# Transformer layer: causal attention, mixture of experts and state-space block

A Trainium2 kernel in raw Bass, and a series of changes to it. Each change is traced through the code, then its result is given.

Attention runs over 16 units, each a pair of heads of one batch entry, with operands split into high and low parts. The tensor engine puts projections, key transposes, scores (S) and maximum scores (M) into three two-bank PSUM ring tensors in the order of `ring_uses`, and `pair_free` waits for the reader of the use three places earlier. The scalar engine raises `exp_done`, the vector engine takes row maxima and scales outputs, and GPSIMD builds the masks and adds up probabilities. Each mixture runs 36 steps over four 512-token groups; `agenda` sorts the norm, routing and weight pieces by time and then by `ORDER`, and each engine issues its pieces between steps. Semaphores order the engines throughout.

## The inputs

The reference program's inputs, by name, type and shape:

~~~text
L0_attn_a_x: float32 [2, 1024, 128]
L0_attn_a_W_qk: float32 [128, 2048]
L0_attn_a_W_out: float32 [1024, 128]
L0_attn_b_W_in: float32 [128, 512]
L0_attn_b_b_in: float32 [512]
L0_attn_b_conv_w: float32 [256, 3]
L0_attn_b_conv_b: float32 [256]
L0_attn_b_W_dt: float32 [256, 64]
L0_attn_b_b_dt: float32 [64]
L0_attn_b_W_B: float32 [256, 64]
L0_attn_b_b_B: float32 [64]
L0_attn_b_W_C: float32 [256, 64]
L0_attn_b_b_C: float32 [64]
L0_attn_b_W_si: float32 [64, 256]
L0_attn_b_b_si: float32 [256]
L0_attn_b_D: float32 [256]
L0_attn_b_W_out: float32 [256, 128]
L0_attn_b_b_out: float32 [128]
L0_ffn_gate_w: float32 [128, 16]
L0_ffn_gate_b: float32 [16]
L0_ffn_shared_wg: float32 [128, 64]
L0_ffn_shared_wu: float32 [128, 64]
L0_ffn_shared_wd: float32 [64, 128]
L0_ffn_experts_wg: float32 [16, 128, 64]
L0_ffn_experts_wu: float32 [16, 128, 64]
L0_ffn_experts_wd: float32 [16, 64, 128]
~~~

## The kernel

This version passes the check below. Parts that the changes do not touch are left out, as marked.

~~~python
from contextlib import ExitStack
import concourse.bass as bass
from concourse import mybir
FP32 = mybir.dt.float32
F32R = mybir.dt.float32r
BF16 = mybir.dt.bfloat16
I32 = mybir.dt.int32
ALU = mybir.AluOpType
ACT = mybir.ActivationFunctionType
AX = mybir.AxisListType
P = 128
BATCH, SEQ, D = 2, 1024, 128
TOKENS = BATCH * SEQ
TILES = TOKENS // P
BANK = 512
GROUPS = TOKENS // BANK
PER = BANK // P
EPS = 1e-5
HEADS, DH = 16, 64
PAIRS = HEADS // 2
QT = SEQ // P
BETA = DH ** -0.5
MASKED = -3.0e38
EXPERTS, INTER = 16, 64
STEPS = EXPERTS // 2 + 1
INNER, STATE, TAPS = 256, 64, 3
def wait(eng, sem, value):
    if not isinstance(value, int) or value > 0:
        eng.wait_ge(sem, value)
def bcast(ap, n):
    return ap.unsqueeze(2).to_broadcast([ap.shape[0], ap.shape[1], n])
class Scope:
    def __init__(self, nc, tag):
        self.nc, self.tag, self.stack = nc, tag, ExitStack()
    def __enter__(self):
        self.stack.__enter__()
        return self
    def __exit__(self, *a):
        return self.stack.__exit__(*a)
    def sb(self, name, shape, dt=FP32):
        return self.stack.enter_context(self.nc.sbuf_tensor(f"{self.tag}_{name}", shape, dt))
    def ps(self, name, n=1):
        banks = [self.stack.enter_context(self.nc.psum_tensor(f"{self.tag}_{name}{i}", [P, BANK], FP32))
                 for i in range(n)]
        return banks if n > 1 else banks[0]
    def sem(self, name):
        return self.stack.enter_context(self.nc.semaphore(f"{self.tag}_{name}"))
# ... lines 48 to 56 left out
def scale_rows(dve, out, x, moments, rstd, done):
    for t in range(x.shape[1]):
        last = dve.tensor_scalar(out[:, t, :], x[:, t, :], moments[:, t, 0:1], rstd[:, t:t + 1], ALU.subtract, ALU.mult)
    last.then_inc(done, 1)
def layernorm_transposed(nc, s, k, load, banks, xn, sync_first, vector_first, gpsimd_work):
    EARLY = GROUPS // BATCH
# ... lines 63 to 69 left out
    inverted = s.sem("inverted")
    transposed, high, low = s.sem("transposed"), s.sem("high"), s.sem("low")
    def grp(t, n):
        return t[:, n * PER:(n + 1) * PER, :]
    def cols(t, n):
        return t[:, n * PER:(n + 1) * PER]
    def norm(eng, n):
        eng.wait_ge(inverted, n + 1)
        scale_rows(eng, grp(xn, n), grp(k.x, n), grp(moments, n), cols(rstd, n), normed)
    def turn(pe, n):
        pe.wait_ge(normed, n + 1)
        for j in range(PER):
            last = pe.transpose(tp[n % EARLY][:, j * P:(j + 1) * P], xn[:, n * PER + j, :], k.ident[:, :])
        last.then_inc(transposed, 1)
    def high_part(act, n):
        act.wait_ge(transposed, n + 1)
        act.activation(k.xhi[:, n * BANK:(n + 1) * BANK], tp[n % EARLY][:, :], ACT.Copy).then_inc(high, 1)
    def low_part(dve, n):
        dve.wait_ge(high, n + 1)
        c = slice(n * BANK, (n + 1) * BANK)
        dve.tensor_tensor(k.xlo[:, c], tp[n % EARLY][:, :], k.xhi[:, c].bitcast(FP32), ALU.subtract).then_inc(low, 1)
    with nc.Block() as block:
        @block.sync
        def _(sp):
            load(sp, x_loaded)
            sync_first(sp)
        @block.gpsimd
        def _(pool):
            gpsimd_work(pool)
# ... lines 99 to 101 left out
            def statistics(n):
                dve.wait_ge(x_loaded[n], 16)
                count[0] = row_statistics(dve, grp(stats, n), grp(moments, n), grp(k.x, n), small, count[0], varied)
            def invert(n):
                dve.wait_ge(rooted, n + 1)
                dve.reciprocal(cols(rstd, n), cols(sd, n)).then_inc(inverted, 1)
# ... lines 108 to 120 left out
        def _(act):
            act.wait_ge(k.ident_made, 2)
            for n in range(GROUPS):
                act.wait_ge(varied, n + 1)
                act.activation(cols(sd, n), grp(moments, n)[:, :, 1], ACT.Sqrt, bias=k.eps[:, :]).then_inc(rooted, 1)
            for n in range(EARLY):
                high_part(act, n)
        @block.tensor
        def _(pe):
            for n in range(EARLY):
                turn(pe, n)
    def later(piece):
        def issue(eng):
            for n in range(EARLY, GROUPS):
                piece(eng, n)
        return issue
    return later(norm), later(turn), later(high_part), later(low_part), low
HALF = QT // 2
UNITS = PAIRS * BATCH
SLOTS = [[(0, 0, 4)], [(1, 1, 4), (3, 3, 4)], [(2, 2, 4), (6, 6, 8)], [(0, 4, 8)], [(1, 4, 8)], [(2, 4, 8)],
         [(3, 4, 8)], [(4, 4, 8)], [(5, 5, 8), (7, 7, 8)]]
NSLOT = len(SLOTS)
MAX_FILLS = [[(0, 0, 1, 0), (1, 0, 2, P)], [(3, 0, 4, 0)], [(2, 0, 3, 0)], [(4, 0, 4, 0)], [(5, 0, 4, 0)],
             [(6, 4, 7, 0)], [(6, 0, 4, 0)], [(7, 0, 4, 0)], [(4, 4, 5, 0), (5, 4, 6, P)], [(7, 4, 8, 0)]]
NMAX = len(MAX_FILLS)
BURSTS = [[(0, 0), (1, 0), (2, 0), (1, 1)], [(3, 0), (2, 1)], [(4, 0)], [(5, 0), (6, 0)], [(7, 0), (8, 0), (8, 1)]]
NBURST = len(BURSTS)
ROUNDS = [[("S", 0)], [("S", 1), ("M", 0), ("S", 2), ("M", 1)], [("S", 3), ("M", 2), ("S", 4), ("M", 3), ("M", 4)],
          [("S", 5), ("M", 5), ("S", 6), ("M", 6), ("M", 7)], [("M", 8), ("S", 7), ("M", 9), ("S", 8)]]
FIRST_OF_HALF = {0: 0, 1: 1}
BURST_OF = [max(r for r, b in enumerate(BURSTS) if any(s == slot for s, _ in b)) for slot in range(NSLOT)]
SUM_NEEDS = [1, 0, 1, 2, 4, 2, 5, 6, 7, 8, 8]
NSUM = len(SUM_NEEDS)
HALF_SUMS = [4, NSUM]
SUMMED_AT = [1, 2, 5, 4, 4, 6, 7, 8, 10]
def ring_uses():
    uses = [("K", 0, 0), ("Q", 0, 0), ("T", 0, 0)] + [("M", 0, m) for m in range(NMAX)] + [("K", 1, 0)]
    for unit in range(UNITS):
        more = unit + 1 < UNITS
        for r, row in enumerate(ROUNDS):
            if r == 0 and more:
                uses.append(("T", unit + 1, 0))
            uses += [(what, unit if what == "S" else unit + 1, n) for what, n in row if what == "S" or more]
            if r == 0 and more:
                uses.append(("Q", unit + 1, 0))
            if r == NBURST - 1 and unit + 2 < UNITS:
                uses.append(("K", unit + 2, 0))
    return uses
def attention(nc, k, w_qk, load_x, load_w_out):
    uses = ring_uses()
    number = {use: i for i, use in enumerate(uses)}
    with Scope(nc, "at") as s:
        def two(name, dt=F32R):
            return [s.sb(f"{name}{u}", [P, SEQ], dt) for u in range(2)]
        qh, ql, kh, kl, m_rows = two("qh"), two("ql"), two("kh"), two("kl"), two("m_rows")
        probs = s.sb("probs", [P, 2, NSLOT * BANK])
        sums = k.x[:, :, :].rearrange("p t d -> p (t d)").rearrange("p (l q) -> p l q", l=2)
# ... lines 178 to 187 left out
        ones = s.sb("ones", [P, DH])
        eye2, mask2 = s.sb("eye2", [P, 2, P], BF16), s.sb("mask2", [P, 2, P], BF16)
        after_query = s.sb("after_query", [P, BANK])
        ring = [s.stack.enter_context(nc.psum_tensor(f"at_ring{i}", [P, 2, BANK], FP32)) for i in range(3)]
        out_ps, misc = s.ps("out"), s.ps("misc")
        consts, cleared = s.sem("consts"), s.sem("cleared")
        w_loaded, w_split = s.sem("w_loaded"), s.sem("w_split")
        proj_ready, hi_done, kt_done = s.sem("proj_ready"), s.sem("hi_done"), s.sem("kt_done")
        k_low, q_low = s.sem("k_low"), s.sem("q_low")
        knat_ps_ready, knat_done = s.sem("knat_ps_ready"), s.sem("knat_done")
        max_ready, max_taken, row_max_done = s.sem("max_ready"), s.sem("max_taken"), s.sem("row_max_done")
        rows_ps_ready, rows_done = s.sem("rows_ps_ready"), s.sem("rows_done")
        scores_ready, exp_done, av_done, summed = s.sem("scores_ready"), s.sem("exp_done"), s.sem("av_done"), s.sem("summed_up")
        den_ready, ln_done, inv_done, out_used = s.sem("den_ready"), s.sem("ln_done"), s.sem("inv_done"), s.sem("out_used")
        wq_view = w_qk.rearrange("d (a c) -> d a c", a=2)
        def rows(l):
            return slice(DH * l, DH * l + DH)
        def pair(what, unit, n=0):
            return ring[number[(what, unit, n)] % 3]
        def pair_free(pe, what, unit, n=0):
            at = number[(what, unit, n)] - 3
            if at < 0:
                return
            before, u, m = uses[at]
            if before == "S":
                pe.wait_ge(exp_done, NSLOT * u + m + 1)
            if before == "M":
                pe.wait_ge(max_taken, NMAX * u + m + 1)
            if before == "K":
                pe.wait_ge(hi_done, 2 * u + 1)
            if before == "Q":
                pe.wait_ge(q_low, u + 1)
            if before == "T":
                pe.wait_ge(knat_done, u + 1)
        def at_slot(slot, seg=0):
            return slot * BANK + P * sum(b - a for _, a, b in SLOTS[slot][:seg])
        def part(slot, seg, a, b):
            at = at_slot(slot, seg) - P * SLOTS[slot][seg][1]
            return probs[:, :, at + a * P:at + b * P]
        def keys_low(eng, unit):
            eng.wait_ge(hi_done, 2 * unit + 1)
            eng.tensor_tensor(kl[unit % 2][:, :], k_t, kh[unit % 2][:, :].bitcast(FP32), ALU.subtract).then_inc(k_low, 1)
        def load_w(sp, p):
            wait(sp, w_split, 2 * p)
            sp.dma_start(w_raw[:, :, :], wq_view[:, :, p * P:(p + 1) * P]).then_inc(w_loaded, 16)
# ... lines 233 to 239 left out
        def set_up(pool):
            split_w(pool, 0)
            pool.memset(eye2[:, :, :], 0.0).then_inc(consts, 1)
            pool.memset(mask2[:, :, :], 0.0).then_inc(consts, 1)
            pool.memset(neg_pick[:, :], 0.0).then_inc(consts, 1)
            pool.memset(after_query[:, :], 0.0).then_inc(consts, 1)
            pool.wait_ge(consts, 4)
            pool.affine_select(out=after_query[:, BANK - P:BANK], in_=after_query[:, BANK - P:BANK], compare_op=ALU.is_ge,
                               fill=MASKED, base=0, pattern=[[-1, P]], channel_multiplier=1).then_inc(consts, 1)
            pool.wait_ge(consts, 5)
            for l in range(2):
                pool.affine_select(out=eye2[rows(l), :, :], in_=eye2[rows(l), :, :], compare_op=ALU.not_equal, fill=1.0,
                                   base=0, pattern=[[DH, 2], [-1, P]], channel_multiplier=1).then_inc(consts, 1)
                pool.affine_select(out=mask2[rows(l), :, :], in_=mask2[rows(l), :, :], compare_op=ALU.is_ge, fill=MASKED,
                                   base=0, pattern=[[DH, 2], [-1, P]], channel_multiplier=1).then_inc(consts, 1)
                pool.affine_select(out=neg_pick[rows(l), :], in_=neg_pick[rows(l), :], compare_op=ALU.not_equal, fill=-1.0,
                                   base=0, pattern=[[-1, QT]], channel_multiplier=1).then_inc(consts, 1)
        def clear(dve):
            dve.memset(ones_r[:, :].bitcast(FP32), 1.0).then_inc(cleared, 1)
            dve.memset(ones[:, :], 1.0).then_inc(cleared, 1)
            dve.memset(row_max[:, :, :], 0.0).then_inc(cleared, 1)
            dve.memset(half_max[:, :, :, :], MASKED).then_inc(cleared, 1)
# ... lines 262 to 265 left out
        with nc.Block() as block:
            @block.sync
            def _(sp):
                for p in range(1, PAIRS):
                    load_w(sp, p)
                sp.wait_ge(knat_ps_ready, UNITS)
                sp.wait_ge(k_low, UNITS)
                load_w_out(sp)
            @block.gpsimd
            def _(pool):
                def add_up(unit, n):
# ... lines 277 to 282 left out
                    def add(a, b, left, right):
                        return pool.tensor_tensor(sums[:, :, a * P:b * P], left, right, ALU.add)
                    def more(a, b, slot, seg):
                        return add(a, b, sums[:, :, a * P:b * P], part(slot, seg, a, b))
# ... lines 287 to 304 left out
                    elif n == 9:
                        done = more(5, 8, 8, 0)
                    else:
                        done = more(7, 8, 8, 1)
                    done.then_inc(summed, 1)
# ... lines 310 to 317 left out
            def _(act):
                def keys_high(unit):
# ... lines 320 to 324 left out
                    act.activation(k_t, bank, ACT.Copy).then_inc(kt_done, 1)
                    act.activation(kh[unit % 2][:, :], bank, ACT.Copy).then_inc(hi_done, 1)
                def queries_high(unit):
                    act.wait_ge(proj_ready, 2 * unit + 2)
                    bank = pair("Q", unit)[:, :, :].rearrange("p h c -> p (h c)")
                    act.activation(qh[unit % 2][:, :], bank, ACT.Copy).then_inc(hi_done, 1)
                def natural_keys(unit):
                    act.wait_ge(knat_ps_ready, unit + 1)
                    for l in range(2):
                        last = act.activation(k_nat[unit % 3][:, :, rows(l)],
                                              pair("T", unit)[:, l, :].rearrange("p (t c) -> p t c", t=QT), ACT.Copy)
                    last.then_inc(knat_done, 1)
# ... lines 337 to 356 left out
                for unit in range(UNITS):
                    more = unit + 1 < UNITS
                    for r, row in enumerate(ROUNDS):
                        if r == 0 and more:
                            natural_keys(unit + 1)
# ... lines 362 to 374 left out
            def _(dve):
                def queries_low(unit):
                    dve.wait_ge(hi_done, 2 * unit + 2)
                    bank = pair("Q", unit)[:, :, :].rearrange("p h c -> p (h c)")
                    dve.tensor_tensor(ql[unit % 2][:, :], bank, qh[unit % 2][:, :].bitcast(FP32), ALU.subtract)\
                       .then_inc(q_low, 1)
                def maxima(unit, m):
                    dve.wait_ge(max_ready, 2 * (NMAX * unit + m) + 2)
                    for i, a, b, at in MAX_FILLS[m]:
                        w, out = (b - a) * P, int(a > 0)
                        if b <= i:
                            last = dve.reduce_max(half_max[:, :, i, out], pair("M", unit, m)[:, :, at:at + w], AX.X)
                            continue
                        for l in range(2):
                            sums_ps = pair("M", unit, m)[:, l, at:at + w]
                            last = dve.tensor_tensor_reduce(
                                out=sums_ps, in0=sums_ps, in1=after_query[:, BANK - w:BANK],
                                scale=1.0, scalar=MASKED, op0=ALU.add, op1=ALU.max,
                                accum_out=half_max[:, l, i, out:out + 1])
                    last.then_inc(max_taken, 1)
                def join_maxima(unit):
                    dve.wait_ge(max_taken, NMAX * (unit + 1))
                    wait(dve, rows_ps_ready, 2 * unit)
                    dve.reduce_max(row_max[:, :, 0:QT], half_max[:, :, :, :], AX.X).then_inc(row_max_done, 1)
                def max_rows(unit):
                    dve.wait_ge(rows_ps_ready, 2 * unit + 2)
                    dve.tensor_tensor(m_rows[unit % 2][:, :].rearrange("r (i q) -> r i q", i=QT),
                                      misc[:, 0:P].unsqueeze(1).to_broadcast([P, QT, P]), bcast(neg_pick[:, :], P), ALU.mult)\
                       .then_inc(rows_done, 1)
                def scale_out(g, half):
                    dve.wait_ge(inv_done, 2 * g + half + 1)
                    dve.wait_ge(av_done, 2 * (NBURST * g + (NBURST if half else 1)))
                    at = (g // BATCH) * TOKENS + (g % BATCH) * SEQ + half * BANK
                    dve.tensor_tensor(k.attn_t[:, at:at + BANK], out_ps[:, :], inv[half][:, :], ALU.mult)\
                       .then_inc(out_used, 1)
                queries_low(0)
                dve.wait_ge(consts, 11)
                for m in range(NMAX):
                    if m == NMAX // 2:
                        low_rest(dve)
                    maxima(0, m)
                join_maxima(0)
                keys_low(dve, 1)
                for unit in range(UNITS):
                    more = unit + 1 < UNITS
                    for r, row in enumerate(ROUNDS):
                        if r == 0:
                            if unit == 0:
                                max_rows(0)
                            if unit:
                                scale_out(unit - 1, 0)
                            if more:
                                queries_low(unit + 1)
                        for what, m in row:
                            if what == "M" and more:
                                maxima(unit + 1, m)
                        if r == NBURST - 1:
                            if more:
                                join_maxima(unit + 1)
                            if unit:
                                scale_out(unit - 1, 1)
                            if more:
                                max_rows(unit + 1)
                            if unit + 2 < UNITS:
                                keys_low(dve, unit + 2)
                for half in range(2):
                    scale_out(UNITS - 1, half)
            @block.tensor
            def _(pe):
                def project(unit, what):
                    p, a = unit // 2, int(what == "K")
                    pe.wait_ge(w_split, 2 * p + 2)
                    pair_free(pe, what, unit)
                    for half in range(2):
                        at = (unit % BATCH) * SEQ + half * BANK
                        c, out = slice(at, at + BANK), pair(what, unit)[:, half, :]
                        pe.matmul(out, w_hi[p % 2][:, a, :], k.xhi[:, c], start=True, stop=False)
                        pe.matmul(out, w_hi[p % 2][:, a, :], k.xlo[:, c], start=False, stop=False)
                        last = pe.matmul(out, w_lo[p % 2][:, a, :], k.xhi[:, c], start=False, stop=True)
                    last.then_inc(proj_ready, 1)
                def turn_keys(unit):
                    pe.wait_ge(kt_done, unit + 1)
                    pair_free(pe, "T", unit)
                    for j in range(QT):
                        for l in range(2):
                            last = pe.transpose(pair("T", unit)[:, l, j * DH:(j + 1) * DH], k_t[rows(l), j * P:(j + 1) * P],
                                                k.ident[rows(l), rows(l)])
                    last.then_inc(knat_ps_ready, 1)
                def max_scores(unit, m):
                    u, out = unit % 2, pair("M", unit, m)
                    pe.wait_ge(hi_done, 2 * unit + 2)
                    pair_free(pe, "M", unit, m)
                    for i, a, b, at in MAX_FILLS[m]:
                        for l in range(2):
                            last = pe.matmul(out[:, l, at:at + (b - a) * P], qh[u][rows(l), i * P:(i + 1) * P],
                                             kh[u][rows(l), a * P:b * P], start=True, stop=True)
                            if (i, a, b, at) == MAX_FILLS[m][-1]:
                                last.then_inc(max_ready, 1)
                def turn_max(unit):
                    pe.wait_ge(row_max_done, unit + 1)
                    wait(pe, ln_done, 2 * unit - 1)
                    for l in range(2):
                        pe.matmul(misc[rows(l), 0:P], row_max[:, l, :], k.ident[:, :], start=True, stop=True)\
                          .then_inc(rows_ps_ready, 1)
                def scores(unit, slot):
                    u, out = unit % 2, pair("S", unit, slot)
                    if slot == 0:
                        pe.wait_ge(rows_done, unit + 1)
                        pe.wait_ge(k_low, unit + 1)
                        pe.wait_ge(q_low, unit + 1)
                    pair_free(pe, "S", unit, slot)
                    for seg, (j, a, b) in enumerate(SLOTS[slot]):
                        q, keys, o = slice(a * P, b * P), slice(j * P, (j + 1) * P), at_slot(slot, seg) - slot * BANK
                        to = [out[:, l, o:o + (b - a) * P] for l in range(2)]
                        for l in range(2):
                            pe.matmul(to[l], kh[u][rows(l), keys], qh[u][rows(l), q], start=True, stop=False)
                        for l in range(2):
                            pe.matmul(to[l], kh[u][rows(l), keys], ql[u][rows(l), q], start=False, stop=False)
                        for l in range(2):
                            pe.matmul(to[l], kl[u][rows(l), keys], qh[u][rows(l), q], start=False, stop=False)
                        for h in range(2 if a == j else 0):
                            for l in range(2):
                                pe.matmul(to[l][:, 0:P], mask2[rows(l), h, :], eye2[rows(l), h, :], start=False, stop=False)
                        for l in range(2):
                            last = pe.matmul(to[l], ones_r[rows(l), :], m_rows[u][rows(l), q], start=False, stop=True)
                            if seg + 1 == len(SLOTS[slot]):
                                last.then_inc(scores_ready, 1)
                def outputs(g, r):
# ... lines 503 to 508 left out
                    for slot, seg in BURSTS[r]:
                        j, a, b = SLOTS[slot][seg]
                        o = (a % HALF) * P
                        for l in range(2):
                            at = at_slot(slot, seg)
                            last = pe.matmul(out_ps[rows(l), o:o + (b - a) * P], k_nat[g % 3][:, j, rows(l)],
                                             probs[:, l, at:at + (b - a) * P], start=(j == 0),
                                             stop=((slot, seg) == BURSTS[r][-1] and r in (0, NBURST - 1)))
                            if (slot, seg) == BURSTS[r][-1]:
                                last.then_inc(av_done, 1)
                def denominators(g, half):
                    pe.wait_ge(summed, NSUM * g + HALF_SUMS[half])
                    if half:
                        pe.wait_ge(rows_done, min(g + 2, UNITS))
                    wait(pe, ln_done, 2 * g + half)
                    for l in range(2):
                        pe.matmul(misc[rows(l), :], ones[:, :], sums[:, l, half * BANK:(half + 1) * BANK],
                                  start=True, stop=True).then_inc(den_ready, 1)
                project(0, "K")
                project(0, "Q")
                turn_keys(0)
                pe.wait_ge(consts, 11)
                pe.wait_ge(cleared, 4)
                for m in range(NMAX):
# ... lines 533 to 537 left out
                for unit in range(UNITS + 1):
                    more = unit + 1 < UNITS
                    for r, row in enumerate(ROUNDS):
                        if r == 0 and unit < UNITS:
                            turn_max(unit)
                        if unit:
                            outputs(unit - 1, r)
                        if r == 1 and unit:
                            denominators(unit - 1, 1)
                        if unit == UNITS:
                            continue
                        if r == 3:
                            denominators(unit, 0)
                        if r == 0 and more:
                            turn_keys(unit + 1)
                        for what, n in row:
                            if what == "S":
                                scores(unit, n)
                            elif more:
                                max_scores(unit + 1, n)
                        if r == 0 and more:
                            project(unit + 1, "Q")
                        if r == NBURST - 1 and unit + 2 < UNITS:
                            project(unit + 2, "K")
RING = 2
BUFS = 3
SPREAD = 4
LAST = STEPS - 1
NSTEPS = STEPS * GROUPS
PREPARE = dict(statistics=-21, root=-17, norm=-16, residual=-15, turn=-14, high=-13,
               low=-13, logits=-10, sigmoid=-9, natural=-8, route1=-8, route2=-7, route3=-6, turn_w=-5, w_high=-5)
FINISH = dict(add_up=0, statistics=2, root=4, norm=4, turn=6, high=7, low=7)
SOURCE_TILES = [[-23, -22.8, -22.6, -22.4], [-20, -19, -18, -17], [-13, -10, -9, -8.7], [-6.4, -6.3, -6.2, -2.5]]
SOURCE_ADDED = [-22, -12.5, -8.5, -1.3]
ORDER = ["source", "add_up", "sigmoid"] + [p for p in PREPARE if p != "sigmoid"]
def agenda(pieces, with_finish, tiles=False):
    found = []
    for n in range(GROUPS):
        for piece in pieces:
            if piece == "source":
                found += [(at, piece, n, t) for t, at in enumerate(SOURCE_TILES[n])] if tiles else \
                    [(SOURCE_ADDED[n], piece, n, 0)]
            if piece in PREPARE:
                at = PREPARE[piece] + STEPS * n
                if piece == "root" and n == 1:
                    at = PREPARE["sigmoid"]
                found.append((at, piece, n, "prepare"))
            if piece in FINISH and (with_finish or piece == "add_up"):
                found.append((FINISH[piece] + STEPS * (n + 1), piece, n, "finish"))
    return sorted(found, key=lambda f: (f[0], ORDER.index(f[1])))
class GroupNorm:
    def __init__(self, s, tag):
        self.xn = s.sb(f"{tag}_xn", [P, PER, D])
        self.stats, self.moments = s.sb(f"{tag}_stats", [P, PER, 6]), s.sb(f"{tag}_moments", [P, PER, 2])
        self.sd, self.rstd = [s.sb(f"{tag}_{n}", [P, PER]) for n in ("sd", "rstd")]
        self.small, self.varied, self.rooted, self.normed, self.turned, self.high, self.low = [
            s.sem(f"{tag}_{n}") for n in ("small", "varied", "rooted", "normed", "turned", "high", "low")]
    def statistics(self, dve, n, x):
        row_statistics(dve, self.stats, self.moments, x, self.small, 2 * n, self.varied)
    def norm(self, dve, n, x):
        dve.wait_ge(self.rooted, n + 1)
        dve.reciprocal(self.rstd[:, :], self.sd[:, :]).then_inc(self.small, 1)
        dve.wait_ge(self.small, 2 * n + 2)
        wait(dve, self.turned, n)
        scale_rows(dve, self.xn, x, self.moments, self.rstd, self.normed)
    def low_part(self, dve, n, lo, hi, bank):
        dve.wait_ge(self.high, n + 1)
        dve.tensor_tensor(lo, bank[:, :], hi.bitcast(FP32), ALU.subtract).then_inc(self.low, 1)
    def root(self, act, n, eps):
        act.wait_ge(self.varied, n + 1)
        act.activation(self.sd[:, :], self.moments[:, :, 1], ACT.Sqrt, bias=eps[:, :]).then_inc(self.rooted, 1)
    def high_part(self, act, n, hi, bank):
        act.wait_ge(self.turned, n + 1)
        act.activation(hi, bank[:, :], ACT.Copy).then_inc(self.high, 1)
    def turn(self, pe, n, bank, ident):
        pe.wait_ge(self.normed, n + 1)
        for t in range(PER):
            last = pe.transpose(bank[:, t * P:(t + 1) * P], self.xn[:, t, :], ident[:, :])
        last.then_inc(self.turned, 1)
def mixture(nc, tag, k, f, source, source_ready=None, load_x=None, weights=None, next_norm=False, store=None, ahead_of=None):
    with Scope(nc, tag) as s:
# ... lines 619 to 627 left out
        hid_ready, down_done, acc_used, stored = s.sem("hid_ready"), s.sem("down_done"), s.sem("acc_used"), s.sem("stored")
        x_loaded = [s.sem(f"x_loaded{n}") for n in range(GROUPS if load_x else 0)]
        sourced, added, summed = s.sem("sourced"), s.sem("added"), s.sem("summed")
        before, after = GroupNorm(s, "before"), GroupNorm(s, "after") if next_norm else None
        score_t = s.sb("score_t", [EXPERTS, BANK])
        full = [P, PER, EXPERTS]
# ... lines 634 to 641 left out
        wt_far = nc.dram_tensor(f"{tag}_wt_far", [2, EXPERTS, BANK], FP32)
# ... lines 643 to 648 left out
        def grp(t, n):
            return t[:, n * PER:(n + 1) * PER, :]
        def cols(n):
            return slice(n * BANK, (n + 1) * BANK)
        def interleave(pieces, emit, step, tiles=False):
            todo = agenda(pieces, next_norm, tiles)
            for g in range(-1, NSTEPS):
# ... lines 656 to 664 left out
        with nc.Block() as block:
            @block.tensor
            def _(pe):
                def up(out, hi, lo, st, n):
                    wh = hi[:, 2 * st:2 * st + 2, :].rearrange("p e i -> p (e i)")
                    wl = lo[:, 2 * st:2 * st + 2, :].rearrange("p e i -> p (e i)")
                    pe.matmul(out[:, :], wh, k.xhi[:, cols(n)], start=True, stop=False)
                    pe.matmul(out[:, :], wh, k.xlo[:, cols(n)], start=False, stop=False)
                    return pe.matmul(out[:, :], wl, k.xhi[:, cols(n)], start=False, stop=True)
                def down(g):
                    n, st = divmod(g, STEPS)
                    pe.wait_ge(hid_ready, g + 1)
                    if st == 0:
                        wait(pe, acc_used, n)
                    for t in range(PER):
                        last = pe.matmul(acc[:, t * P:(t + 1) * P], hid[g % BUFS][:, t * P:(t + 1) * P],
                                         f.wd[:, st, :], start=(st == 0 and t == 0), stop=(st == LAST),
                                         skip_group_check=True)
                    last.then_inc(down_done, 1)
                def step(g):
# ... lines 685 to 689 left out
                    if g == NSTEPS:
                        down(g - 2)
                        return down(g - 1)
                    n, st = divmod(g, STEPS)
                    r = g % RING
                    if st == 0:
                        pe.wait_ge(before.low, n + 1)
                    if g == 1:
                        pe.wait_ge(added, GROUPS)
# ... lines 699 to 702 left out
                    if g == 0:
                        emit("turn_w", 0, "first")
                        emit("logits", 1, "first")
                    if g > 1:
                        down(g - 2)
                def emit(piece, n, kind):
# ... lines 709 to 717 left out
                    elif piece == "turn":
                        if n == 0:
                            pe.wait_ge(before.low, GROUPS)
                        else:
                            pe.wait_ge(nat_read, GROUPS)
                            pe.wait_ge(after.low, n)
                        after.turn(pe, n, misc[0], k.ident)
                    elif piece == "logits" and (n != 1 or kind == "first"):
                        if n == 0 and weights:
                            pe.wait_ge(low_split, 1)
                        pe.wait_ge(before.low, n + 1)
                        wait(pe, wt_done, n)
                        o = misc[1][0:EXPERTS, :]
# ... lines 731 to 734 left out
                    elif piece == "natural":
                        pe.wait_ge(scored, n + 1)
                        if next_norm:
                            wait(pe, after.low, n - 2)
                        for t in range(PER):
                            last = pe.transpose(misc[0][:, t * EXPERTS:(t + 1) * EXPERTS],
# ... lines 741 to 750 left out
                def step(g):
                    if g is None or g == NSTEPS:
                        return
                    act.wait_ge(g_ready, g + 1)
                    wait(act, hid_ready, g - BUFS + 1)
                    act.activation(gate[g % BUFS][:, :], g_ps[g % RING][:, :], ACT.Silu).then_inc(gated, 1)
# ... lines 757 to 785 left out
            def _(dve):
                count = [0]
                def then(ins):
                    count[0] += 1
                    ins.then_inc(route_step, 1)
                    dve.wait_ge(route_step, count[0])
# ... lines 792 to 804 left out
                def emit(piece, n, kind):
# ... lines 806 to 860 left out
                    elif piece == "add_up":
                        dve.wait_ge(down_done, STEPS * (n + 1))
                        dve.wait_ge(summed, n + 1)
                        dve.tensor_tensor(grp(k.x, n), grp(k.xr, n),
# ... lines 865 to 888 left out
                def emit(piece, n, kind):
                    wait(pool, summed, n)
                    pool.wait_ge(before.normed, n + 1)
                    pool.tensor_tensor(grp(k.xr, n), grp(k.x, n), before.xn[:, :, :], ALU.add).then_inc(summed, 1)
# ... lines 893 to 932 left out
class StateSpaceWeights:
    def __init__(self, s, ins):
        KT = INNER // P
# ... lines 936 to 947 left out
        def dma(dst, src):
            slow = src.ap[-1][0] != 1
            sp.dma_start(dst, src, allow_slow_non_contiguous=slow).then_inc(self.loaded, 16)
            self.count += 16
        def col(v):
            return v.rearrange("(c p) -> p c", p=P)
# ... lines 954 to 969 left out
    def split_high(self, act):
        act.wait_ge(self.w_in_loaded, 16)
        act.activation(self.w_in_hi[:, :], self.w_in[:, :], ACT.Copy).then_inc(self.split, 1)
    def split_low(self, dve):
        dve.wait_ge(self.split, 1)
        dve.tensor_tensor(self.w_in_lo[:, :], self.w_in[:, :], self.w_in_hi[:, :].bitcast(FP32), ALU.subtract)
def state_space(nc, k, v, z):
    KT = INNER // P
    PAD = TAPS - 1
    SETS = BATCH * KT
    MAIN = 2 * SETS
    GATE_BANKS = 5
    with Scope(nc, "ss") as s:
# ... lines 983 to 986 left out
        def room(n):
            used[0] += n
            return k.attn_t[:, used[0] - n:used[0]]
# ... lines 990 to 1007 left out
        def fill(i):
            gate, i = divmod(i, MAIN)
            h, i = divmod(i, SETS)
            b, c = divmod(i, KT)
            return gate * KT + c, b, h
        def bank(i):
            return i if i < MAIN else 8 - GATE_BANKS + (i - MAIN) % GATE_BANKS
        def tokens(b, h):
            return slice(b * SEQ + h * BANK, b * SEQ + (h + 1) * BANK)
        def on_gpsimd(h, i):
            return h == 0 or i % 2 == 0
        def half(h):
            return slice(h * BANK, (h + 1) * BANK)
        with nc.Block() as block:
# ... lines 1022 to 1046 left out
            def _(pe):
                def project_in(i):
                    m, b, h = fill(i)
                    if i >= MAIN:
                        pe.wait_ge(in_used, bank(i) + 1 if i < MAIN + GATE_BANKS else i - GATE_BANKS + 1)
                    o, c, r = ps[bank(i)][:, :], slice(m * P, (m + 1) * P), tokens(b, h)
                    pe.matmul(o, v.w_in_hi[:, c], k.xhi[:, r], start=True, stop=False)
                    pe.matmul(o, v.w_in_hi[:, c], k.xlo[:, r], start=False, stop=False)
                    pe.matmul(o, v.w_in_lo[:, c], k.xhi[:, r], start=False, stop=True).then_inc(in_ready, 1)
                def states(h):
                    for q, name in enumerate(("dt", "B", "C")):
# ... lines 1058 to 1076 left out
                def project(h, sets):
                    if sets[0] == 0:
                        pe.wait_ge(yt_done, h + 1)
                    for i in sets:
# ... lines 1081 to 1084 left out
                        pe.matmul(ps[3 * h + i % 3][:, :], w_si[r, c * P:(c + 1) * P], yt[r, half(h)],
                                  start=True, stop=True).then_inc(si_ready, 1)
                for i in range(MAIN + GATE_BANKS):
                    project_in(i)
# ... lines 1089 to 1114 left out
                def gates(h):
                    act.wait_ge(ssm_ready, 3 * h + 1)
                    act.activation(dt_t[:, half(h)], ps[3 * h][:, :], ACT.Sigmoid, bias=b_s["dt"][:, :])\
                       .then_inc(dt_done, 1)
                def root(h):
                    act.wait_ge(varied, h + 1)
                    act.activation(sd[:, h, :], moments[:, h, :, 1], ACT.Sqrt, bias=k.eps[:, :]).then_inc(rooted, 1)
                def copy(h):
                    act.wait_ge(yt_ready, h + 1)
                    act.activation(yt[:, half(h)], ps[6 + h][:, :], ACT.Copy).then_inc(yt_done, 1)
# ... lines 1125 to 1139 left out
            def _(dve):
                count = [0]
                def then(ins):
                    count[0] += 1
                    ins.then_inc(link, 1)
                    dve.wait_ge(link, count[0])
# ... lines 1146 to 1159 left out
                def scan(h):
# ... lines 1161 to 1169 left out
                    dve.scalar_tensor_tensor(out=y[:, r], in0=ps[3 * h + 2][:, :], scalar=b_s["C"][:, :],
                                             in1=state[:, r], op0=ALU.add, op1=ALU.mult).then_inc(y_done, 1)
                def natural(h):
                    return ps[6 + h][:, :].rearrange("p (t s) -> p t s", s=STATE)
                def statistics(h):
                    dve.wait_ge(nat_ready, h + 1)
                    count[0] = row_statistics(dve, stats[:, h, :, :], moments[:, h, :, :], natural(h), link, count[0], varied)
                def norm(h):
                    dve.wait_ge(rooted, h + 1)
                    then(dve.reciprocal(rstd[:, h, :], sd[:, h, :]))
                    scale_rows(dve, y_c[:, h, :, :], natural(h), moments[:, h, :, :], rstd[:, h, :], normed)
# ... lines 1181 to 1210 left out
    def pick(prefix):
        return {n[len(prefix):]: a for n, a in ins.items() if n.startswith(prefix)}
# ... lines 1213 to 1222 left out
            def _(pool):
                pool.memset(k.eps[:, :], EPS).then_inc(ident_made, 1)
                pool.memset(k.ident[:, :], 0.0).then_inc(ident_made, 1)
                pool.wait_ge(ident_made, 2)
                pool.affine_select(out=k.ident[:, :], in_=k.ident[:, :], compare_op=ALU.not_equal, fill=1.0,
                                   base=0, pattern=[[-1, P]], channel_multiplier=1)
        def load_x(sp, sems):
            for n in range(GROUPS):
                sp.dma_start(k.x[:, n * PER:(n + 1) * PER, :], x_view[:, n * PER:(n + 1) * PER, :])\
                  .then_inc(sems[n], 16)
# ... lines 1233 to 1236 left out
            def load_w_out(sp):
                sp.dma_start(k.room[:, :].rearrange("r (p n) -> r p n", p=PAIRS),
                             ins["attn_a_W_out"].rearrange("(p r) n -> r p n", r=P)).then_inc(w_out_loaded, 16)
# ... lines 1240 to 1242 left out
def rest(nc, k, r, ins, pick, load_x, w_out_loaded, out_view):
    KT = INNER // P
# ... lines 1245 to 1257 left out
        def attention_out(pe, tile, out):
            for p in range(PAIRS):
                last = pe.matmul(out, k.attn_t[:, p * TOKENS + tile * P:p * TOKENS + (tile + 1) * P], w_out[:, p, :],
                                 start=(p == 0), stop=(p == PAIRS - 1))
            return last
# ... lines 1263 to 1267 left out
        def ssm_out(pe, tile, out):
            for c in range(KT):
                last = pe.matmul(out, z[c][:, tile * P:(tile + 1) * P], ssm.w_out[:, c, :],
                                 start=(c == 0), stop=(c == KT - 1))
            return last
        mixture(nc, "m2", k, f, ssm_out, store=out_view)
def kernel(**inputs):
# ... lines 1275 to 1279 left out
    for name, a in inputs.items():
        a = np.ascontiguousarray(a)
        arrays[f"in_{name}"] = a
        ins[name[len("L0_"):]] = nc.dram_tensor(f"in_{name}", a.shape, mybir.dt.from_np(a.dtype),
                                                kind="ExternalInput").ap()
    out = nc.dram_tensor("out", (BATCH, SEQ, D), FP32, kind="ExternalOutput").ap()
# ... lines 1286 to 1289 left out
~~~

## The check

Each version is built for the chip and then run in the instruction-level simulator with its race detector on. The run must end, and the outputs must be finite and agree with the reference within bounds. A version can fail by a data race (a PSUM bank conflict among them), a semaphore race, a deadlock, NaN or inf, wrong values, a read of memory that it has not written, or a refusal by the build. The simulator fills memory that was never written with NaN and refuses most reads of bytes that still belong to an earlier tile.

## Change 1, to the kernel above

~~~diff
--- before.py
+++ after.py
@@ -408,13 +408,13 @@
                     dve.tensor_tensor(k.attn_t[:, at:at + BANK], out_ps[:, :], inv[half][:, :], ALU.mult)\
                        .then_inc(out_used, 1)
                 queries_low(0)
-                dve.wait_ge(consts, 11)
                 for m in range(NMAX):
                     if m == NMAX // 2:
                         low_rest(dve)
                     maxima(0, m)
                 join_maxima(0)
                 keys_low(dve, 1)
+                dve.wait_ge(consts, 9)
                 for unit in range(UNITS):
                     more = unit + 1 < UNITS
                     for r, row in enumerate(ROUNDS):
@@ -465,11 +465,19 @@
                     pe.wait_ge(hi_done, 2 * unit + 2)
                     pair_free(pe, "M", unit, m)
                     for i, a, b, at in MAX_FILLS[m]:
+                        diag = b == i + 1
                         for l in range(2):
                             last = pe.matmul(out[:, l, at:at + (b - a) * P], qh[u][rows(l), i * P:(i + 1) * P],
-                                             kh[u][rows(l), a * P:b * P], start=True, stop=True)
-                            if (i, a, b, at) == MAX_FILLS[m][-1]:
+                                             kh[u][rows(l), a * P:b * P], start=True, stop=not diag)
+                            if not diag and (i, a, b, at) == MAX_FILLS[m][-1]:
                                 last.then_inc(max_ready, 1)
+                        for h in range(2 if diag else 0):
+                            o = at + (i - a) * P
+                            for l in range(2):
+                                last = pe.matmul(out[:, l, o:o + P], eye2[rows(l), h, :], mask2[rows(l), h, :],
+                                                 start=False, stop=h == 1)
+                                if h == 1 and (i, a, b, at) == MAX_FILLS[m][-1]:
+                                    last.then_inc(max_ready, 1)
                 def turn_max(unit):
                     pe.wait_ge(row_max_done, unit + 1)
                     wait(pe, ln_done, 2 * unit - 1)
~~~

The change adds the causal mask to diagonal blocks in max_scores with eye2 and mask2 matmuls, and moves the vector engine's wait on consts below the first maxima, with 9 for 11. Two things are to be checked: whether half_max stays right when maxima still adds after_query to those PSUM blocks, and whether every vector read of after_query and neg_pick follows its writes in set_up.

`diag = b == i + 1` holds in `MAX_FILLS` for exactly the fills that escape `if b <= i:` in `maxima`. For `(3, 0, 4, 0)`, `o` is 384, the last 128 of 512 columns, and `after_query[:, BANK - w:BANK]` is nonzero only there, where key exceeds query. `eye2` selects the query and `mask2` gives `MASKED` for the same elements. A masked element therefore gets -3.0e38 twice, overflows to -inf in PSUM and loses the maximum, while an allowed one gets only zeros, so `half_max` holds the same values. In `MAX_FILLS[0]` the second fill's `start=True` comes after the first fill's mask matmuls; the Trainium skill's PSUM page says that it clears bits, not data. `max_ready` still rises by two per fill list.

`set_up` raises `consts` 4 + 1 + 6 = 11 times. The tensor queue holds `pe.wait_ge(consts, 11)` ahead of its first loop over `NMAX`, and `maxima(0, 0)` waits for `max_ready` at 2, which only `max_scores` raises. Every read of `after_query` thus follows all eleven. `neg_pick` is read in `max_rows`, later on the vector queue, where the wait for 9 meets a count of 11.

Verdict: it passes the check.

Result: the version passed the check.

## Change 2, to the kernel above

~~~diff
--- before.py
+++ after.py
@@ -145,8 +145,8 @@
 NMAX = len(MAX_FILLS)
 BURSTS = [[(0, 0), (1, 0), (2, 0), (1, 1)], [(3, 0), (2, 1)], [(4, 0)], [(5, 0), (6, 0)], [(7, 0), (8, 0), (8, 1)]]
 NBURST = len(BURSTS)
-ROUNDS = [[("S", 0)], [("S", 1), ("M", 0), ("S", 2), ("M", 1)], [("S", 3), ("M", 2), ("S", 4), ("M", 3), ("M", 4)],
-          [("S", 5), ("M", 5), ("S", 6), ("M", 6), ("M", 7)], [("M", 8), ("S", 7), ("M", 9), ("S", 8)]]
+ROUNDS = [[("S", 0)], [("S", 1), ("M", 0), ("S", 2), ("M", 1)], [("M", 2), ("S", 3), ("S", 4), ("M", 3), ("M", 4)],
+          [("M", 5), ("S", 5), ("S", 6), ("M", 6), ("M", 7)], [("S", 7), ("M", 8), ("S", 8), ("M", 9)]]
 FIRST_OF_HALF = {0: 0, 1: 1}
 BURST_OF = [max(r for r, b in enumerate(BURSTS) if any(s == slot for s, _ in b)) for slot in range(NSLOT)]
 SUM_NEEDS = [1, 0, 1, 2, 4, 2, 5, 6, 7, 8, 8]
@@ -565,7 +565,9 @@
 LAST = STEPS - 1
 NSTEPS = STEPS * GROUPS
 PREPARE = dict(statistics=-21, root=-17, norm=-16, residual=-15, turn=-14, high=-13,
-               low=-13, logits=-10, sigmoid=-9, natural=-8, route1=-8, route2=-7, route3=-6, turn_w=-5, w_high=-5)
+               low=-13, logits=-10, sigmoid=-9, natural=-8, route1=-8, route2=-7, route3=-6, turn_w=-3, w_high=-3)
+SOONER = dict.fromkeys(PREPARE, 2) | dict(natural=1, route1=1)
+SHORT = dict(turn_w=1, w_high=1)
 FINISH = dict(add_up=0, statistics=2, root=4, norm=4, turn=6, high=7, low=7)
 SOURCE_TILES = [[-23, -22.8, -22.6, -22.4], [-20, -19, -18, -17], [-13, -10, -9, -8.7], [-6.4, -6.3, -6.2, -2.5]]
 SOURCE_ADDED = [-22, -12.5, -8.5, -1.3]
@@ -578,7 +580,7 @@
                 found += [(at, piece, n, t) for t, at in enumerate(SOURCE_TILES[n])] if tiles else \
                     [(SOURCE_ADDED[n], piece, n, 0)]
             if piece in PREPARE:
-                at = PREPARE[piece] + STEPS * n
+                at = PREPARE[piece] + STEPS * n - (SOONER[piece] if n > 1 else n * SHORT.get(piece, 0))
                 if piece == "root" and n == 1:
                     at = PREPARE["sigmoid"]
                 found.append((at, piece, n, "prepare"))
~~~

The change reorders score and maximum fills in the last three ROUNDS and moves PREPARE pieces in agenda, with later turn_w and w_high and offsets from SOONER and SHORT. Two things are to be checked: whether every pair_free wait on exp_done or max_taken is met by work not queued behind it, and whether turn_w of each group precedes the next group's logits, which wait on wt_done.

`ring_uses` and the tensor loop both walk `ROUNDS`, so `number` matches issue order, and `pair_free` looks three uses back for three ring tensors. The order is now S1 M0 S2 M1, M2 S3 S4 M3 M4, M5 S5 S6 M6 M7, S7 M8 S8 M9. M2 waits for M0, S3 for S2, S4 for M1, S7 for S6, M9 for S7: each named use was issued three places earlier. S still ascends 0 to 8 and M 0 to 9, as `NSLOT * u + m + 1` and `NMAX * u + m + 1` require. Every row keeps its set, so the vector loop issues the same list of `maxima`, each waiting only for `max_ready` of matmuls already ahead.

`logits` of group n carries `wait(pe, wt_done, n)`. For group 1, `emit("turn_w", 0, "first")` stands directly before `emit("logits", 1, "first")`. `turn_w` of group 1 falls at -3 + 9 - 1 = 5 and `logits` of group 2 at -10 + 18 - 2 = 6. `turn_w` of group 2 falls at 13 and `logits` of group 3 at 15. Each turn is ahead of the wait on the tensor queue, with `route3` earlier still, at 3 and 10.

Verdict: it passes the check.

Result: the version passed the check.

## Change 3, on top of change 2

~~~diff
--- before.py
+++ after.py
@@ -567,7 +567,6 @@
 PREPARE = dict(statistics=-21, root=-17, norm=-16, residual=-15, turn=-14, high=-13,
                low=-13, logits=-10, sigmoid=-9, natural=-8, route1=-8, route2=-7, route3=-6, turn_w=-3, w_high=-3)
 SOONER = dict.fromkeys(PREPARE, 2) | dict(natural=1, route1=1)
-SHORT = dict(turn_w=1, w_high=1)
 FINISH = dict(add_up=0, statistics=2, root=4, norm=4, turn=6, high=7, low=7)
 SOURCE_TILES = [[-23, -22.8, -22.6, -22.4], [-20, -19, -18, -17], [-13, -10, -9, -8.7], [-6.4, -6.3, -6.2, -2.5]]
 SOURCE_ADDED = [-22, -12.5, -8.5, -1.3]
@@ -580,7 +579,7 @@
                 found += [(at, piece, n, t) for t, at in enumerate(SOURCE_TILES[n])] if tiles else \
                     [(SOURCE_ADDED[n], piece, n, 0)]
             if piece in PREPARE:
-                at = PREPARE[piece] + STEPS * n - (SOONER[piece] if n > 1 else n * SHORT.get(piece, 0))
+                at = PREPARE[piece] + STEPS * n - (SOONER[piece] if n > 1 else 0)
                 if piece == "root" and n == 1:
                     at = PREPARE["sigmoid"]
                 found.append((at, piece, n, "prepare"))
~~~

The change removes SHORT, so turn_w and w_high of group 1 take their PREPARE time without the one-step advance, while groups 2 and 3 keep SOONER. Two things are to be checked: whether agenda places turn_w of group 1 ahead of logits of group 2, which wait on wt_done, and whether w_high of group 1 is issued before any activation that depends on it.

`SOONER` applies only `if n > 1`, so `turn_w` of group 1 falls at -3 + 9 = 6, while `logits` of group 2 falls at -10 + 18 - 2 = 6. `agenda` breaks the tie by `ORDER.index`, and `ORDER` follows `PREPARE`, where `logits` is listed before `turn_w`. The tensor queue therefore holds `logits` of group 2 first. That piece carries `wait(pe, wt_done, n)` with n = 2, and group 1's weights have not been turned, so only group 0 has counted: `wt_done` stands at 1. The Trainium skill's TensorE page says that matmuls start and complete in program order, so the transposes of `turn_w` cannot pass the blocked queue.

On the scalar engine `w_high` of group 1 falls at 6 and `sigmoid` of group 2 at 7, so no order there is at fault. But `w_high` has nothing to copy until `turn_w` of group 1 has run. The circle closes: `logits` of group 2 waits for the second count, that count needs the turn of group 1, and the turn stands behind `logits`. The tensor engine stops for good, and every engine waiting on it stops too.

Verdict: it deadlocks.

Result: the version deadlocked.

~~~text
DeadlockException: Deadlock detected!
simulate(): machine quiescent with 42 timeline(s) still parked — deadlock:
  core 0 I-6942: parked on DeviceAcquire { device: Engine { engine: PE, component: WAIT_STAGE }, role: OTHER, parts: DeviceParts { mask: 65535, mode: 0 } }
  core 0 I-6942: parked on SemWait { wait: SyncWait { sync_type: semaphore, id: 181, ant_name: Some("m1_wt_done"), wait_mode: sem_ge_imm, wait_value: Some(2), wait_reg: None }, receive_overhead_ns: 29 }
  core 0 I-6943: parked on DeviceAcquire { device: Engine { engine: PE, component: WAIT_STAGE }, role: OTHER, parts: DeviceParts { mask: 65535, mode: 0 } }
  core 0 I-6944: parked on DeviceAcquire { device: Engine { engine: PE, component: WAIT_STAGE }, role: OTHER, parts: DeviceParts { mask: 65535, mode: 0 } }
[cut]
~~~

## Change 4, on top of change 2

~~~diff
--- before.py
+++ after.py
@@ -580,7 +580,7 @@
                 found += [(at, piece, n, t) for t, at in enumerate(SOURCE_TILES[n])] if tiles else \
                     [(SOURCE_ADDED[n], piece, n, 0)]
             if piece in PREPARE:
-                at = PREPARE[piece] + STEPS * n - (SOONER[piece] if n > 1 else n * SHORT.get(piece, 0))
+                at = PREPARE[piece] + STEPS * n
                 if piece == "root" and n == 1:
                     at = PREPARE["sigmoid"]
                 found.append((at, piece, n, "prepare"))
~~~

The change drops the SOONER and SHORT offsets from agenda, so, apart from root of group 1, every group's PREPARE pieces are spaced by STEPS alone, with turn_w and w_high at -3. Two things are to be checked: whether turn_w of each group precedes the next group's logits, which wait on wt_done, and whether natural and after.turn keep an order in which their waits on after.low and nat_read can be met.

`at = PREPARE[piece] + STEPS * n` puts `turn_w` of group n at 9n - 3 and `logits` of group n + 1 at 9n - 1. For group 1 that is 6 against 8, and for group 2 it is 15 against 17. `logits` of group 1 is issued only as `"first"`, directly after `emit("turn_w", 0, "first")`. So each `wait(pe, wt_done, n)` has all n earlier turns ahead of it on the tensor queue.

`FINISH` puts `after.turn` at 15, 24, 33 and 42. The one for group 0 waits for `before.low` at 4; `low` of group 3 falls at 14 and its `turn` at 13. `natural` of group 3 falls at 19 and waits for `after.low` at 1, which the vector engine's `low` at 16 supplies after that `after.turn`. The `after.turn` at 24 waits for `nat_read` at 4, and the last `natural` is already queued at 19; its `after.low` count of 1 came at 16. Later ones need `low` at 25 and 34. `turn_w` of groups 2 and 3 ties at 15 and 24, and `ORDER` puts `turn` first; the waits named here for the two tied `after.turn` pieces are fed by pieces timed before each tie. Every wait can be met.

Verdict: it passes the check.

Result: the version passed the check.

## Change 5, on top of change 4

~~~diff
--- before.py
+++ after.py
@@ -565,9 +565,7 @@
 LAST = STEPS - 1
 NSTEPS = STEPS * GROUPS
 PREPARE = dict(statistics=-21, root=-17, norm=-16, residual=-15, turn=-14, high=-13,
-               low=-13, logits=-10, sigmoid=-9, natural=-8, route1=-8, route2=-7, route3=-6, turn_w=-3, w_high=-3)
-SOONER = dict.fromkeys(PREPARE, 2) | dict(natural=1, route1=1)
-SHORT = dict(turn_w=1, w_high=1)
+               low=-13, logits=-10, sigmoid=-9, natural=-8, route1=-8, route2=-7, route3=-6, turn_w=-5, w_high=-5)
 FINISH = dict(add_up=0, statistics=2, root=4, norm=4, turn=6, high=7, low=7)
 SOURCE_TILES = [[-23, -22.8, -22.6, -22.4], [-20, -19, -18, -17], [-13, -10, -9, -8.7], [-6.4, -6.3, -6.2, -2.5]]
 SOURCE_ADDED = [-22, -12.5, -8.5, -1.3]
~~~

The change moves turn_w and w_high from -3 to -5 in PREPARE and deletes the SOONER and SHORT tables. Two things are to be checked: whether ORDER puts turn_w and the next group's turn, which now share a time in agenda, in a sequence whose waits can be met, and whether route3 of each group is issued early enough for the earlier turn_w.

`turn` of group n + 1 falls at -14 + 9(n + 1) = 9n - 5, the time that `turn_w` of group n now has. `ORDER` lists `turn` before `turn_w`, so `turn` goes first. It waits for `normed` at n + 2, from the vector engine's `norm` at 9n - 7, which in turn waits for `rooted` and for `turned` of group n. All of those pieces are timed before 9n - 5, and none waits for `turn_w` of group n. After the pair comes `logits` of group n + 1 at 9n - 1, whose `wait(pe, wt_done, n + 1)` has the turn four steps ahead of it. Group 0 is turned by `emit("turn_w", 0, "first")`, directly before `emit("logits", 1, "first")`.

`route3` of group n falls at 9n - 6, one step ahead of `turn_w`, after `route1` at 9n - 8 and `route2` at 9n - 7. The vector engine's `low` of group n + 1, which needs the shared-time `turn`, comes at 9n - 4, behind `route3`, so it cannot hold `route3` back.

The deleted tables have no reader: in the version it starts from, the line reads `at = PREPARE[piece] + STEPS * n`.

Verdict: it passes the check.

Result: the version passed the check.

## Change 6, on top of change 4

~~~diff
--- before.py
+++ after.py
@@ -145,8 +145,8 @@
 NMAX = len(MAX_FILLS)
 BURSTS = [[(0, 0), (1, 0), (2, 0), (1, 1)], [(3, 0), (2, 1)], [(4, 0)], [(5, 0), (6, 0)], [(7, 0), (8, 0), (8, 1)]]
 NBURST = len(BURSTS)
-ROUNDS = [[("S", 0)], [("S", 1), ("M", 0), ("S", 2), ("M", 1)], [("M", 2), ("S", 3), ("S", 4), ("M", 3), ("M", 4)],
-          [("M", 5), ("S", 5), ("S", 6), ("M", 6), ("M", 7)], [("S", 7), ("M", 8), ("S", 8), ("M", 9)]]
+ROUNDS = [[("S", 0)], [("S", 1), ("M", 0), ("S", 2), ("M", 1)], [("S", 3), ("M", 2), ("S", 4), ("M", 3), ("M", 4)],
+          [("S", 5), ("M", 5), ("S", 6), ("M", 6), ("M", 7)], [("M", 8), ("S", 7), ("M", 9), ("S", 8)]]
 FIRST_OF_HALF = {0: 0, 1: 1}
 BURST_OF = [max(r for r, b in enumerate(BURSTS) if any(s == slot for s, _ in b)) for slot in range(NSLOT)]
 SUM_NEEDS = [1, 0, 1, 2, 4, 2, 5, 6, 7, 8, 8]
~~~

The change restores the base kernel's order of score and maximum fills in the last three ROUNDS, leaving turn_w and w_high at -3. Two things are to be checked: whether each pair_free wait on exp_done or max_taken names the use that last held that ring buffer, and whether the tensor, scalar and vector queues can all advance through the new order without waiting on one another in a cycle.

`ring_uses` and the tensor loop take the same `ROUNDS`, and `pair_free` uses `number[...] - 3` against `% 3`, so the named use is the one that last held that buffer. The cycle is S1 M0 S2 M1, S3 M2 S4 M3 M4, S5 M5 S6 M6 M7, M8 S7 M9 S8, then K, T, S0, Q. S3 waits for M0, M2 for S2, M8 for S6, S8 for M8, K for S7, T for M9 and S0 for S8. S ascends 0 to 8 and M 0 to 9, so each count names its own use.

Every one of those uses is issued three places before its wait. Rows keep their sets, so the vector loop's list is unchanged, and `maxima` needs only `max_ready` from matmuls ahead. Its last round puts `join_maxima` before `max_rows`. `max_rows` of the next unit needs `turn_max`, which the tensor queue issues after S8 and K and which waits for `row_max_done` from that `join_maxima`. S8 needs M8 taken, which precedes `join_maxima`. On the scalar queue `natural_keys` needs `turn_keys`, issued before S0. No queue waits for work behind itself, and `turn_w` at 9n - 3 still precedes `logits` at 9n - 1.

Verdict: it passes the check.

Result: the version passed the check.
